# A change to a kernel

A Trainium2 kernel in raw Bass. Each change is traced through the code before it is run; then its result is given, and at the end why.

## The inputs

From the reference program:

~~~python
kernel_name = 'mk_flamingo_gated_d1_seqx_r8_32e749'
~~~

The reference program's inputs, by name, type and shape:

~~~text
x: float32 [16, 256, 128]
ctx_1024: float32 [16, 64, 128]
mask_1x1xSxS2_ik0: int32 [1, 1, 256, 64]
g_xattn: float32 [1]
g_ffn: float32 [1]
L0_xattn_wq: float32 [128, 128]
L0_xattn_bq: float32 [128]
L0_xattn_wk: float32 [128, 128]
L0_xattn_bk: float32 [128]
L0_xattn_wv: float32 [128, 128]
L0_xattn_bv: float32 [128]
L0_xattn_wo: float32 [128, 128]
L0_xattn_bo: float32 [128]
L0_ffn_router_w: float32 [128, 8]
L0_ffn_router_b: float32 [8]
L0_ffn_w1: float32 [8, 128, 1024]
L0_ffn_b1: float32 [8, 1024]
L0_ffn_w2: float32 [8, 512, 128]
L0_ffn_b2: float32 [8, 128]
~~~

## The kernel

This version passes the check below. Parts that the changes do not touch are left out, as marked.

~~~python
from contextlib import ExitStack
import concourse.bass as bass
from concourse import mybir
ALU = mybir.AluOpType
ACT = mybir.ActivationFunctionType
AX = mybir.AxisListType
F32 = mybir.dt.float32
F32R = mybir.dt.float32r
BF16 = mybir.dt.bfloat16
I32 = mybir.dt.int32
P = 128
MASKED = -(2.0 ** 100)
def need(eng, sem, value):
    if isinstance(value, int) and value <= 0:
        return
    eng.wait_ge(sem, value)
def gated_xattn_moe(nc, x, ctx_in, mask, g_xattn, g_ffn, wq, bq, wk, bk, wv, bv, wo, bo,
                    router_w, router_b, w1, b1, w2, b2, out):
    B, S, D = x.shape
    C = ctx_in.shape[1]
    H = 16
    DK = D // H
    E = router_w.shape[1]
    F2 = w1.shape[2]
    F = F2 // 2
    FB = F // P
    TB = S // P
    T = B * TB
    N = B * S
    G = 4
    HG = H // G
    SLOT = P // G
    H2 = H // 2
    PAIRS = H // 2
    SCALE = float(DK) ** -0.5
    EPS = 1e-5
    CH = 4
    CT = T // CH
    NF = 4
    FP = NF // 2
    SG = 4
    KB = B // 2
    ROW = 2 * D + 8
    REGION = N + P
    FT = T + E - 1
    SPARE = FT - T
    ROWS = E * REGION + SPARE * P
    NO_TOKEN = 2 * N
    GT = 4 * TB
    GROUPS = [(0, 3), (3, 6), (6, 9), (9, 11), (11, 13), (13, 16)]
    LAST_GROUP = len(GROUPS) - 1
    EARLY = 3
    ET = GROUPS[EARLY][1] * TB
# ... lines 54 to 56 left out
    for n, (b0, b1_) in enumerate(GROUPS):
        for b in range(b0, b1_):
            routed_by[b] = n
    LATE = B - 4
    logits_at = {b: b + (3 if b < LATE else 2) for b in range(B)}
    choose_at = [logits_at[b_end - 1] for b0, b_end in GROUPS]
    place_at = [n + 1 for n in choose_at]
    choose_at[LAST_GROUP] = place_at[LAST_GROUP] = B + 9
    routed = nc.dram_tensor("routed_rows", (ROWS, ROW), F32, kind="Internal").ap()
    pad_block = routed[E * REGION:E * REGION + P, :].rearrange("(a b) r -> a (b r)", a=16)
    out_rows = out.rearrange("b s d -> (b s) d")
    with ExitStack() as stack:
        def sb(name, shape, dt=F32):
            return stack.enter_context(nc.sbuf_tensor("sb_" + name, shape, dt))
        def sem(name):
            return stack.enter_context(nc.semaphore(name))
        ident = sb("ident", [P, P])
        identb = sb("identb", [P, P], BF16)
        before = sb("before", [P, P], BF16)
# ... lines 76 to 131 left out
        pT = sb("pT", [P, G, 2, S])
        inv = sb("inv", [P, S])
        oT = sb("oT", [P, S])
        hold = sb("hold", [1, 1])
        st2 = sb("st2", [P, TB, 6])
# ... lines 137 to 156 left out
        NR = T1
# ... lines 158 to 182 left out
        def bank(name, n=1):
            return stack.enter_context(nc.psum_tensor("ps_" + name, [P, n * 512], F32))
        psA = bank("A", 2)
        psB = [bank(f"B{g}") for g in range(G)]
        psO = bank("O")
        psY = bank("Y")
        shift_parts = shift[:, :, :].rearrange("p t (g x) -> p t g x", g=G)
# ... lines 190 to 192 left out
        ctx_sem, mask_sem, wk_sem, wv_sem, wqk_sem, w_in, w_big = (
            sem(n) for n in ("ctx_sem", "mask_sem", "wk_sem", "wv_sem", "wqk_sem", "w_in", "w_big"))
        x_in = [sem(f"x_in{c}") for c in range(CH)]
        const_pool, const_dve = sem("const_pool"), sem("const_dve")
        pads_in = sem("pads_in")
        ctx_psum, ctx_evac, ctx_evac1, shift_zero, mask_dve, mask_psum, mask_evac = (
            sem(n) for n in ("ctx_psum", "ctx_evac", "ctx_evac1", "shift_zero", "mask_dve", "mask_psum", "mask_evac"))
        k_psum, k_evac, k4_ready, k8_act, k8_dve = (
            sem(n) for n in ("k_psum", "k_evac", "k4_ready", "k8_act", "k8_dve"))
        one_ready, qm_pool = sem("one_ready"), sem("qm_pool")
        v_psum, v_ready, v_zero, wv_swapped = sem("v_psum"), sem("v_ready"), sem("v_zero"), sem("wv_swapped")
        tanh_done, bv_ready, bo_psum, bo_sum, bo_ready, b1_turned, b1_ready, b2_ready = (
            sem(n) for n in ("tanh_done", "bv_ready", "bo_psum", "bo_sum", "bo_ready", "b1_turned", "b1_ready", "b2_ready"))
        stats_done, rstd_ready, xh_dve, xh_act = (sem(n) for n in ("stats_done", "rstd_ready", "xh_dve", "xh_act"))
        rstd_step, rstd2_step = sem("rstd_step"), sem("rstd2_step")
        t_psum, t_evac, q_psum, q_ready, qm_ready = (
            sem(n) for n in ("t_psum", "t_evac", "q_psum", "q_ready", "qm_ready"))
        a_psum, a_max, shift_hi, shift_ready, shift_psum, sm_ready = (
            sem(n) for n in ("a_psum", "a_max", "shift_hi", "shift_ready", "shift_psum", "sm_ready"))
        b_psum, p_ready, pv_done, inv_ready, o_ready = (
            sem(n) for n in ("b_psum", "p_ready", "pv_done", "inv_ready", "o_ready"))
        wo_psum, xb_ready, x2_ready, st2_done, mv2_ready, rstd2_ready, h_ready = (
            sem(n) for n in ("wo_psum", "xb_ready", "x2_ready", "st2_done", "mv2_ready", "rstd2_ready", "h_ready"))
        sigmoid_set = sem("sigmoid_set")
        t2_psum, t2_evac, lg_psum, lg_ready = (sem(n) for n in ("t2_psum", "t2_evac", "lg_psum", "lg_ready"))
        route_dve, onehot_ready, rank_psum, rank_read, region_ready, pos_ready, scattered = (
            sem(n) for n in ("route_dve", "onehot_ready", "rank_psum", "rank_read", "region_ready", "pos_ready", "scattered"))
        table_dve, table1_ready, table_ready, pad_ready, padded = (
            sem(n) for n in ("table_dve", "table1_ready", "table_ready", "pad_ready", "padded"))
        scattered1, w1_act = sem("scattered1"), sem("w1_act")
        row_in = [sem(f"row_in{k}") for k in range(NR)]
        stored = [sem(f"stored{k}") for k in range(NR)]
        fo_ready = [sem(f"fo_ready{k}") for k in range(NR)]
        fx_psum, fx_ready, w1_ready, g_psum, a_psum2, sig_ready, hid_ready, y_psum, res_ready = (
            sem(n) for n in ("fx_psum", "fx_ready", "w1_ready", "g_psum", "a_psum2", "sig_ready", "hid_ready", "y_psum",
                             "res_ready"))
        W_IN = 8 * 16
        W_PARTS = 4
        W_BIG = (2 * W_PARTS + 1) * 16
        IDENT = 2
        CONSTANTS = 14
        FIRST = -1
        def streamed(b):
            return NF <= b < B
        def turned_by(b):
            return FP + b - NF + 1
        def in_pair(b):
            return b // 2 + 1 if b < NF else turned_by(b)
        def up_bank(k):
            return (psA[:, 0:512], psB[3][:, :])[k]
        def gate_bank(k):
            return (psA[:, 512:1024], psB[2][:, :])[k]
        def turn2_bank(b):
            return psB[1] if b < B - 2 else psB[0]
        def rank_bank(n):
            return psB[2] if n < LAST_GROUP else psB[0]
        def has(b):
            return 0 <= b < B
# ... lines 251 to 280 left out
            def fetch(u, k):
                need(sp, stored[k], 16 * u)
                r = sp.value_load(tile_row[0:1, bass.ds(NR * u + k, 1)], min_val=0, max_val=ROWS - P)
                sp.dma_start(fr[:, k, :], routed[bass.ds(r, P), :]).then_inc(row_in[k], 16)
# ... lines 285 to 300 left out
        def _(pool):
# ... lines 302 to 323 left out
            def rstd(c):
                t0, t1 = c * SG, (c + 1) * SG
                pool.wait_ge(stats_done, 2 * t1)
                need(pool, rstd_ready, 2 * c)
                pool.tensor_scalar(neg1[:, 0:SG], mv1[:, t0:t1, 0], -1.0, None, ALU.mult).then_inc(rstd_step, 1)
                pool.tensor_scalar(ve1[:, 0:SG], mv1[:, t0:t1, 1], EPS, None, ALU.add).then_inc(rstd_step, 1)
                pool.wait_ge(rstd_step, 2 * c + 2)
                pool.tensor_tensor(rstd1[:, t0:t1], ve1[:, 0:SG], minus_half[:, 0:SG], ALU.pow).then_inc(rstd_ready, 1)
                pool.wait_ge(rstd_ready, 2 * c + 1)
                pool.tensor_tensor(nmr1[:, t0:t1], neg1[:, 0:SG], rstd1[:, t0:t1], ALU.mult).then_inc(rstd_ready, 1)
            def add_bias(b):
                pool.wait_ge(bo_ready, 1)
                pool.wait_ge(t_psum, in_pair(b))
                pool.tensor_tensor(xr[:, b * TB:(b + 1) * TB, 0:D], xr[:, b * TB:(b + 1) * TB, 0:D],
                                   bo_g[:, None, :].to_broadcast([P, TB, D]), ALU.add).then_inc(xb_ready, 1)
            def queries(b):
                pool.wait_ge(q_ready, in_pair(b))
                pool.tensor_copy(qm[:, b, :], qT[:, b, :]).then_inc(qm_pool, 1)
            def scatter(t):
                b = t // TB
                pool.wait_ge(pos_ready, routed_by[b] + 1)
                pool.wait_ge(h_ready, t + 1)
                pool.indirect_dma_start(
                    routed[:, :], bass.IndirectOffsetOnAxis(ap=pos[:, t:t + 1], axis=0),
                    xr[:, t, :], None, bounds_check=ROWS - 1, oob_is_err=True)\
                    .then_inc(scattered1 if t < ET else scattered, 16)
            def rstd_2(b):
                par = b % 2
                pool.wait_ge(mv2_ready, TB * (b + 1))
                need(pool, h_ready, TB * (b - 1))
                need(pool, rstd2_ready, 2 * b)
                pool.tensor_scalar(neg2[:, :], mv2[:, par, :, 0], -1.0, None, ALU.mult).then_inc(rstd2_step, 1)
                pool.tensor_scalar(ve2[:, :], mv2[:, par, :, 1], EPS, None, ALU.add).then_inc(rstd2_step, 1)
                pool.wait_ge(rstd2_step, 2 * b + 2)
                pool.tensor_tensor(rstd2[:, par, :], ve2[:, :], minus_half[:, 0:TB], ALU.pow).then_inc(rstd2_ready, 1)
                pool.wait_ge(rstd2_ready, 2 * b + 1)
                pool.tensor_tensor(nmr2[:, par, :], neg2[:, :], rstd2[:, par, :], ALU.mult).then_inc(rstd2_ready, 1)
            for c in range(4):
                rstd(c)
# ... lines 363 to 365 left out
            for i in range(0, B):
                room = 3 if i in (B - 4, B - 3) else 2
                if i < B - 1 and sent < ready:
                    pool.wait_ge(b_psum, G * (i + 1))
                    scatter(sent)
                    sent += 1
# ... lines 372 to 377 left out
                if i == B - 1:
                    pool.wait_ge(p_ready, G * (B - 1) + 1)
                while sent < ready and room:
                    scatter(sent)
# ... lines 382 to 399 left out
            def residual(t):
                e = pool.value_load(tile_expert[0:1, t:t + 1], min_val=0, max_val=E - 1)
                k = t % NR
                pool.wait_ge(row_in[k], 16 * (t // NR + 1))
                pool.tensor_tensor(fr[:, k, 0:D], fr[:, k, 0:D],
                                   b2_g[:, bass.ds(e, 1), :].rearrange("p o d -> p (o d)"), ALU.add).then_inc(res_ready, 1)
            def store(t):
                u, k = t // NR, t % NR
                pool.wait_ge(fo_ready[k], u + 1)
                pool.indirect_dma_start(
                    out_rows, bass.IndirectOffsetOnAxis(ap=fr[:, k, 2 * D:2 * D + 1].bitcast(I32), axis=0),
                    fo[:, k, :], None, bounds_check=N - 1, oob_is_err=False).then_inc(stored[k], 16)
# ... lines 412 to 441 left out
        def _(act):
# ... lines 443 to 446 left out
            def values_in(c):
                act.wait_ge(v_psum, c + 1)
                act.wait_ge(v_zero, 1)
                for half in range(2):
                    r0 = C * half
                    act.activation(v_st[r0:r0 + C, 4 * c:4 * c + 4, :, 16:48]
                                   .rearrange("p b g (k h d) -> p (b g) k h d", h=2, d=DK)[:, :, :, half, :],
                                   psB[c][r0:r0 + C, :].rearrange("p (n k h d) -> p n k h d", k=2, h=2, d=DK)
                                   [:, :, :, half, :], ACT.Copy).then_inc(v_ready, 1)
            def normalize(j):
                act.wait_ge(rstd_ready, 2 * (j + 1))
                for k in range(1, 4, 2):
                    t = 4 * j + k
                    act.activation(xh[:, j % 2, k, :], xr[:, t, 0:D], ACT.Identity, bias=nmr1[:, t:t + 1],
                                   scale=rstd1[:, t:t + 1]).then_inc(xh_act, 1)
            def normalize_rows(b):
                act.wait_ge(rstd_ready, 2 * (b * TB // SG + 1))
                act.wait_ge(t_psum, turned_by(b) - 2)
                for k in range(TB):
                    t = TB * b + k
                    act.activation(xh[:, b % 2, k, :], xr[:, t, 0:D], ACT.Identity, bias=nmr1[:, t:t + 1],
                                   scale=rstd1[:, t:t + 1]).then_inc(xh_act, 1)
            def turn_out(j):
                act.wait_ge(t_psum, j + 1)
                act.activation(turned[:, j % 2, :], (psO, psY)[j % 2][:, :], ACT.Copy).then_inc(t_evac, 1)
            def rows_out(b):
                act.wait_ge(t_psum, turned_by(b))
                act.wait_ge(q_psum, turned_by(b) - 2)
                act.activation(turned[:, b % 2, 0:S], psB[1][:, S:2 * S], ACT.Copy).then_inc(t_evac, 1)
            def queries(j):
                act.wait_ge(q_psum, j + 1)
                act.activation(qT[:, 2 * j:2 * j + 2, :].rearrange("p b s -> p (b s)"),
                               (psA, psO)[j % 2][:, 0:512], ACT.Identity, bias=b_q[:, 0:1]).then_inc(q_ready, 1)
            def queries_out(b):
                act.wait_ge(q_psum, turned_by(b))
                act.activation(qT[:, b, :], psB[0][:, S:2 * S], ACT.Identity, bias=b_q[:, 0:1]).then_inc(q_ready, 1)
            def keys(c):
                act.wait_ge(k_psum, c + 1)
                act.activation(kT[:, KB * c:KB * c + KB, :].rearrange("p b c -> p (b c)"), psA[:, c * 512:(c + 1) * 512],
                               ACT.Identity, bias=b_k[:, 0:1]).then_inc(k_evac, 1)
            def keys8(c, h):
                act.wait_ge(k_evac, c + 1)
                act.wait_ge(const_dve, 4)
                act.activation(k8[:, KB * c:KB * c + KB, h, :], kT[:, KB * c:KB * c + KB, :], ACT.Copy,
                               scale=head8[:, h:h + 1]).then_inc(k8_act, 1)
# ... lines 492 to 515 left out
            def exps(i):
                need(act, pv_done, i)
                if i == 0:
                    act.wait_ge(k4_ready, 2 * HG)
                    act.wait_ge(k8_dve, H2)
                for g in range(G):
                    act.wait_ge(b_psum, G * i + g + 1)
                    act.activation(pT[:, g, :, :].rearrange("p a s -> p (a s)"), psB[g][:, :], ACT.Exp, scale=SCALE)\
                        .then_inc(p_ready, 1)
            def norm2(b):
                par = b % 2
                act.wait_ge(rstd2_ready, 2 * b + 2)
                for k in range(TB):
                    t = TB * b + k
                    act.activation(xr[:, t, D:2 * D], xr[:, t, 0:D], ACT.Identity, bias=nmr2[:, par, k:k + 1],
                                   scale=rstd2[:, par, k:k + 1]).then_inc(h_ready, 1)
            def logits_out(b):
                act.wait_ge(lg_psum, b + 1)
                if streamed(logits_at[b] + 3):
                    act.wait_ge(q_psum, turned_by(logits_at[b] + 3))
                act.activation(lg_raw[:, TB * b:TB * (b + 1), :].rearrange("p t e -> p (t e)"), psB[0][:, 0:TB * E], ACT.Copy)\
                    .then_inc(lg_ready, 1)
            def turn2_out(b):
                act.wait_ge(t2_psum, b + 1)
                need(act, lg_psum, b - 1)
                if streamed(b + 6):
                    act.wait_ge(t_psum, turned_by(b + 6))
                act.activation(h2T[:, b % 2, :], turn2_bank(b)[:, 0:S], ACT.Copy).then_inc(t2_evac, 1)
            def shifts(b):
                act.wait_ge(shift_psum, b + 1)
                need(act, b_psum, G * (b - 1))
                act.activation(sm[:, b % 2, :], psY16[:, 0:S], ACT.Copy).then_inc(sm_ready, 1)
# ... lines 548 to 566 left out
            def weights(t):
                k = t % 2
                e = act.value_load(tile_expert[0:1, t:t + 1], min_val=0, max_val=E - 1)
                need(act, a_psum2, t - 1)
                act.activation(w_1s[:, k, 0:F], w_1[:, bass.ds(e, 1), 0:F].rearrange("p o f -> p (o f)"), ACT.Copy)\
                    .then_inc(w1_act, 1)
            def rows(t):
                k = t % 2
                act.wait_ge(fx_psum, t + 1)
                need(act, a_psum2, t - 1)
                act.activation(fxT[:, k, :], psB[1][:, 0:P], ACT.Copy).then_inc(fx_ready, 1)
            def gates_of(t):
                k = t % 2
                e = act.value_load(tile_expert[0:1, t:t + 1], min_val=0, max_val=E - 1)
                act.wait_ge(g_psum, t + 1)
                for f in range(FB):
                    act.activation(sig[:, k, f * P:(f + 1) * P], gate_bank(k)[:, f * P:(f + 1) * P], ACT.Sigmoid,
                                   bias=b1T[:, bass.ds(e, 1), FB + f:FB + f + 1].rearrange("p o f -> p (o f)"))\
                        .then_inc(sig_ready, 1)
# ... lines 586 to 618 left out
        def _(dve):
# ... lines 620 to 648 left out
            dve.tensor_copy(ctxT[:, 0:8, :, :],
                            psO[:, :].rearrange("p (b c) -> p b c", b=8)[:, :, None, :].to_broadcast([P, 8, 2, C])).then_inc(ctx_evac, 1)
            dve.wait_ge(mask_sem, 16)
            dve.tensor_scalar(mask_b[:, :, :, :], mask_i[:, :, None, :].to_broadcast([P, TB, 2, C]), 0.0, MASKED,
                              ALU.is_equal, ALU.mult).then_inc(mask_dve, 1)
            def statistics(c):
                t0, t1 = c * SG, (c + 1) * SG
                dve.wait_ge(x_in[t0 // CT], 16)
                need(dve, stats_done, 2 * t0)
                for t in range(t0, t1):
                    dve.bn_stats(stats[:, t - t0, :], xr[:, t, 0:D]).then_inc(stats_done, 1)
                dve.wait_ge(stats_done, t0 + t1)
                for t in range(t0, t1):
                    dve.bn_aggr(mv1[:, t, :], stats[:, t - t0, :]).then_inc(stats_done, 1)
            def queries(j):
                dve.wait_ge(q_ready, j + 1)
                dve.tensor_copy(qm[:, 2 * j:2 * j + 2, :], qT[:, 2 * j:2 * j + 2, :]).then_inc(qm_ready, 1)
            def normalize(j):
                dve.wait_ge(rstd_ready, 2 * j + 1)
                for k in range(0, 4, 2):
                    t = 4 * j + k
                    dve.tensor_scalar(xh[:, j % 2, k, :], xr[:, t, 0:D], mv1[:, t, 0:1], rstd1[:, t:t + 1],
                                      ALU.subtract, ALU.mult).then_inc(xh_dve, 1)
            def keys4(c, h):
                dve.wait_ge(k_evac, c + 1)
                dve.tensor_scalar(k4[:, KB * c:KB * c + KB, h, :], kT[:, KB * c:KB * c + KB, :], head4[:, h:h + 1], None,
                                  ALU.mult).then_inc(k4_ready, 1)
            def keys8(c, h):
                dve.wait_ge(k_evac, c + 1)
                dve.tensor_scalar(k8[:, KB * c:KB * c + KB, h, :], kT[:, KB * c:KB * c + KB, :], head8[:, h:h + 1], None,
                                  ALU.mult).then_inc(k8_dve, 1)
            statistics(0)
            dve.wait_ge(wv_sem, 16)
# ... lines 682 to 698 left out
            queries(0)
            keys4(1, 0)
            def biases():
                dve.wait_ge(w_in, W_IN)
                dve.tensor_copy(b_vb[:, :], b_v[:, 0:1].to_broadcast([P, P])).then_inc(bv_ready, 1)
            def output_bias():
                dve.wait_ge(bo_psum, 1)
                dve.tensor_tensor(bo_g[:, :], psO[:, P:2 * P], b_o[:, :], ALU.add).then_inc(bo_sum, 1)
                dve.tensor_copy(b1T[:, :, :].rearrange("p e k -> p (e k)"), psO[:, 0:E * F2 // P])\
                    .then_inc(b1_ready, 1)
                dve.wait_ge(bo_sum, 1)
                dve.wait_ge(tanh_done, 1)
                dve.tensor_scalar(bo_g[:, :], bo_g[:, :], tanh_g[:, 0:1], None, ALU.mult).then_inc(bo_ready, 1)
            dve.wait_ge(const_dve, 12)
            def invert(b):
                dve.wait_ge(pv_done, b + 1)
                need(dve, o_ready, b)
                dve.reciprocal(inv[:, :], psO[:, S:2 * S]).then_inc(inv_ready, 1)
                dve.wait_ge(inv_ready, b + 1)
                need(dve, wo_psum, b)
                dve.tensor_tensor(oT[:, :], psO[:, 0:S], inv[:, :], ALU.mult).then_inc(o_ready, 1)
            def maximum(b, t):
                dve.wait_ge(a_psum, TB * b + t + 1)
                dve.tensor_reduce(top[:, b % 2, t, :], psA[:, :].rearrange("p (h k) -> p h k", k=C), AX.X,
                                  ALU.max).then_inc(a_max, 1)
            def add_residual(b):
                dve.wait_ge(wo_psum, b + 1)
                dve.wait_ge(xb_ready, b + 1)
                dve.scalar_tensor_tensor(out=xr[:, TB * b:TB * (b + 1), 0:D],
                                         in0=psY[:, 0:S].rearrange("p (t d) -> p t d", d=D),
                                         scalar=tanh_g[:, 0:1], in1=xr[:, TB * b:TB * (b + 1), 0:D],
                                         op0=ALU.mult, op1=ALU.add).then_inc(x2_ready, 1)
            def statistics2(b):
                dve.wait_ge(x2_ready, b + 1)
                for k in range(TB):
                    dve.bn_stats(st2[:, k, :], xr[:, TB * b + k, 0:D]).then_inc(st2_done, 1)
            def moments2(b):
                dve.wait_ge(st2_done, TB * (b + 1))
                need(dve, rstd2_ready, 2 * (b - 1))
                for k in range(TB):
                    dve.bn_aggr(mv2[:, b % 2, k, :], st2[:, k, :]).then_inc(mv2_ready, 1)
            def shift_high(b):
                dve.wait_ge(a_max, TB * (b + 1))
                need(dve, shift_psum, b)
                if b == 0:
                    dve.wait_ge(shift_zero, 1)
                dve.tensor_scalar(shift_parts[:, :, :, 0:HG], tops[:, b % 2, :, :, :], -1.0, None, ALU.mult)\
                    .then_inc(shift_hi, 1)
            def shift_low(b):
                dve.wait_ge(shift_hi, b + 1)
                dve.scalar_tensor_tensor(out=shift_parts[:, :, :, HG:2 * HG], in0=tops[:, b % 2, :, :, :], scalar=-1.0,
                                         in1=shift_parts[:, :, :, 0:HG], op0=ALU.mult, op1=ALU.subtract)\
                    .then_inc(shift_ready, 1)
            def choose(n):
                b0, b_end = GROUPS[n]
                t0, t1 = b0 * TB, b_end * TB
                nt = t1 - t0
                r = 7 * n
                dve.wait_ge(lg_ready, b_end)
                dve.tensor_tensor(lg[:, 0:nt, :], lg_raw[:, t0:t1, :], b_r[:, None, :].to_broadcast([P, nt, E]), ALU.add)\
                    .then_inc(route_dve, 1)
                dve.wait_ge(route_dve, r + 1)
                dve.tensor_reduce(lmax[:, 0:nt], lg[:, 0:nt, :], AX.X, ALU.max).then_inc(route_dve, 1)
                dve.wait_ge(route_dve, r + 2)
                dve.tensor_tensor(leq[:, 0:nt, :], lg[:, 0:nt, :], lmax[:, 0:nt, None].to_broadcast([P, nt, E]),
                                  ALU.is_equal).then_inc(route_dve, 1)
                dve.wait_ge(route_dve, r + 3)
                dve.tensor_tensor(lrev[:, 0:nt, :], leq[:, 0:nt, :], rev_expert[:, None, :].to_broadcast([P, nt, E]),
                                  ALU.mult).then_inc(route_dve, 1)
                dve.wait_ge(route_dve, r + 4)
                dve.tensor_reduce(lbest[:, 0:nt], lrev[:, 0:nt, :], AX.X, ALU.max).then_inc(route_dve, 1)
                dve.wait_ge(route_dve, r + 5)
                dve.tensor_tensor(onehot[:, t0:t1, :], lrev[:, 0:nt, :], lbest[:, 0:nt, None].to_broadcast([P, nt, E]),
                                  ALU.is_equal).then_inc(onehot_ready, 1)
            def place(n):
                b0, b_end = GROUPS[n]
                t0, t1 = b0 * TB, b_end * TB
                nt = t1 - t0
                r = 7 * n
                dve.wait_ge(rank_psum, n + 1)
                need(dve, region_ready, n)
                dve.tensor_tensor(slot[:, 0:nt, :], rank_bank(n)[:, 0:nt * E].rearrange("p (t e) -> p t e", e=E),
                                  region0[:, None, :].to_broadcast([P, nt, E]), ALU.add).then_inc(route_dve, 1)
                dve.wait_ge(route_dve, r + 6)
                dve.tensor_tensor(region0[:, :], rank_bank(n)[:, nt * E:(nt + 1) * E], region0[:, :], ALU.add)\
                    .then_inc(region_ready, 1)
                dve.tensor_tensor(slot1[:, 0:nt, :], slot[:, 0:nt, :], onehot[:, t0:t1, :], ALU.mult).then_inc(route_dve, 1)
                dve.wait_ge(route_dve, r + 7)
                with nc.allow_low_precision(reason="row numbers: integers below 2**24"):
                    dve.tensor_reduce(pos[:, t0:t1], slot1[:, 0:nt, :], AX.X, ALU.add).then_inc(pos_ready, 1)
            for i in range(FIRST, B - 1):
                if has(i - 1):
                    invert(i - 1)
                if has(i + 1):
                    maximum(i + 1, 0)
                if i == FIRST:
                    queries(1)
                    biases()
                if i == 0:
                    output_bias()
                    statistics(3)
                if has(i - 1):
                    add_residual(i - 1)
                    statistics2(i - 1)
                    moments2(i - 1)
                for n, (b0, b_end) in enumerate(GROUPS):
                    if place_at[n] == i:
                        place(n)
                if has(i + 1):
                    maximum(i + 1, 1)
                if has(i + 1):
                    shift_high(i + 1)
                    shift_low(i + 1)
                if i == FIRST:
                    for h in range(1, HG):
                        keys4(1, h)
                    for h in range(HG, H2):
                        keys8(1, h)
                if 0 <= i < 4:
                    statistics(4 + i)
                for n, (b0, b_end) in enumerate(GROUPS):
                    if choose_at[n] == i:
                        choose(n)
            chain = [0]
            def link(ins):
                chain[0] += 1
                ins.then_inc(table_dve, 1)
                dve.wait_ge(table_dve, chain[0])
            def first_table():
                link(dve.tensor_tensor(count_i, region0[0:1, :], region_first[0:1, :], ALU.subtract))
                link(dve.tensor_scalar(count_i, count_i, -P, None, ALU.bitwise_and))
                link(dve.tensor_copy(full, count_i))
                link(dve.tensor_tensor_scan(cum, full, zero_e[:, :], 0.0, ALU.add, ALU.add))
                link(dve.tensor_scalar(jump, full, -1.0, float(REGION), ALU.mult, ALU.add))
                link(dve.tensor_tensor(past[:, 0:T1, :], tile_0[:, 0:T1, :], cum[:, None, :].to_broadcast([1, T1, E]), ALU.is_ge))
                link(dve.tensor_tensor(jumps[:, 0:T1, :], past[:, 0:T1, :], jump[:, None, :].to_broadcast([1, T1, E]), ALU.mult))
                with nc.allow_low_precision(reason="expert numbers: integers below 8"):
                    dve.tensor_reduce(tile_expert[:, 0:T1], past[:, 0:T1, :], AX.X, ALU.add).then_inc(table1_ready, 1)
                link(dve.tensor_reduce(r_sum[:, 0:T1], jumps[:, 0:T1, :], AX.X, ALU.add))
                dve.tensor_tensor(tile_row[:, 0:T1], tile_0[:, 0:T1, 0], r_sum[:, 0:T1], ALU.add).then_inc(table1_ready, 1)
            def tiles_taken():
                link(dve.tensor_tensor(part, full, cum, ALU.subtract))
                link(dve.tensor_scalar(part, part, float(T1 * P), 0.0, ALU.add, ALU.max))
                dve.memset(taken[:, E:E + 1], 0.0).then_inc(table_dve, 1)
                chain[0] += 1
                link(dve.tensor_tensor(taken[:, 0:E], part, full, ALU.min))
                link(dve.tensor_tensor(step_e, taken[:, 1:E + 1], taken[:, 0:E], ALU.subtract))
                link(dve.tensor_scalar(step_e, step_e, float(REGION), None, ALU.add))
            def tiles_left():
                link(dve.scalar_tensor_tensor(out=count_i, in0=region0[0:1, :], scalar=float(P - 1), in1=region_first[0:1, :],
                                              op0=ALU.add, op1=ALU.subtract))
                link(dve.tensor_scalar(count_i, count_i, -P, None, ALU.bitwise_and))
                link(dve.tensor_tensor(full, count_i, taken[:, 0:E], ALU.subtract))
                link(dve.tensor_tensor_scan(cum2, full, zero_e[:, :], 0.0, ALU.add, ALU.add))
                link(dve.tensor_tensor(jump2, step_e, full, ALU.subtract))
            def second_table():
                link(dve.tensor_tensor(past[:, :, :], tile_0[:, :, :], cum2[:, None, :].to_broadcast([1, T2, E]), ALU.is_ge))
                link(dve.tensor_tensor(jumps[:, :, :], past[:, :, :], jump2[:, None, :].to_broadcast([1, T2, E]), ALU.mult))
                link(dve.tensor_reduce(e_sum, past[:, :, :], AX.X, ALU.add))
            def second_rows():
                link(dve.tensor_reduce(r_sum, jumps[:, :, :], AX.X, ALU.add))
                dve.tensor_scalar(tile_expert[:, T1:FT], e_sum, float(E - 1), None, ALU.min).then_inc(table_ready, 1)
                dve.scalar_tensor_tensor(out=tile_row[:, T1:FT], in0=r_sum, scalar=taken[:, 0:1], in1=tile_0[:, :, 0],
                                         op0=ALU.add, op1=ALU.add).then_inc(table_ready, 1)
            def expert(t):
                return dve.value_load(tile_expert[0:1, t:t + 1], min_val=0, max_val=E - 1)
            def weights(t, e):
                k = t % 2
                f0 = F if t < T1 else 0
                need(dve, a_psum2, t - 1)
                dve.tensor_copy(w_1s[:, k, f0:], w_1[:, bass.ds(e, 1), f0:].rearrange("p o f -> p (o f)"))\
                    .then_inc(w1_ready, 1)
            def gate(t):
                k = t % 2
                e = dve.value_load(tile_expert[0:1, t:t + 1], min_val=0, max_val=E - 1)
                dve.wait_ge(a_psum2, t + 1)
                need(dve, y_psum, t - 1)
                for f in range(FB):
                    dve.wait_ge(sig_ready, FB * t + f + 1)
                    dve.scalar_tensor_tensor(
                        out=hid[:, k, f * P:(f + 1) * P], in0=up_bank(k)[:, f * P:(f + 1) * P],
                        scalar=b1T[:, bass.ds(e, 1), f:f + 1].rearrange("p o f -> p (o f)"),
                        in1=sig[:, k, f * P:(f + 1) * P], op0=ALU.add, op1=ALU.mult).then_inc(hid_ready, 1)
            def finish(t):
                k = t % NR
                dve.wait_ge(y_psum, t + 1)
                dve.wait_ge(res_ready, t + 1)
                need(dve, stored[k], 16 * (t // NR))
                dve.scalar_tensor_tensor(out=fo[:, k, :], in0=(psO, psY)[t % 2][:, 0:D], scalar=tanh_g[:, 1:2],
                                         in1=fr[:, k, 0:D], op0=ALU.mult, op1=ALU.add).then_inc(fo_ready[k], 1)
            invert(B - 2)
            first_table()
# ... lines 891 to 896 left out
            moments2(B - 2)
            place(LAST_GROUP - 1)
            invert(B - 1)
            gate(0)
            coming = expert(2)
            for t in range(FT):
# ... lines 903 to 915 left out
                if t == 4:
                    choose(LAST_GROUP)
                if t == 5:
                    place(LAST_GROUP)
                    dve.wait_ge(region_ready, LAST_GROUP + 1)
                    dve.tensor_copy(pad_i[:, :], region0[0:1, :]).then_inc(pad_ready, 1)
# ... lines 922 to 929 left out
        def _(pe):
# ... lines 931 to 936 left out
            def project_keys(c):
                pe.wait_ge((ctx_evac, ctx_evac1)[c], 1)
                pe.matmul(psA[:, c * 512:(c + 1) * 512], w_k[:, :], ctxT[:, 8 * c:8 * c + 8, 0, :],
                          start=True, stop=True).then_inc(k_psum, 1)
# ... lines 941 to 949 left out
            def turn_in(j):
                pe.wait_ge(xh_dve, 2 * (j + 1))
                pe.wait_ge(xh_act, 2 * (j + 1))
                for k in range(4):
                    last = pe.transpose((psO, psY)[j % 2][:, k * P:(k + 1) * P], xh[:, j % 2, k, :], ident[:, :])
                last.then_inc(t_psum, 1)
            def project(j):
                pe.wait_ge(t_evac, j + 1)
                pe.wait_ge(k_evac, 1)
                pe.matmul((psA, psO)[j % 2][:, 0:512], w_q[:, :], turned[:, j % 2, :], start=True, stop=True)\
                    .then_inc(q_psum, 1)
            def project_values(c):
                if c == 0:
                    pe.wait_ge(wv_swapped, 2)
                if c == 3:
                    pe.wait_ge(mask_evac, 1)
                for k in range(4):
                    last = pe.matmul(psB[c][:, k * D:(k + 1) * D], ctxT[:, 4 * c + k, :, :].rearrange("p r c -> p (r c)"),
                                     w_vp[:, :], start=True, stop=True)
                last.then_inc(v_psum, 1)
            def biases():
                pe.wait_ge(w_in, W_IN)
                pe.wait_ge(bv_ready, 1)
                pe.wait_ge(q_ready, FP)
                pe.transpose(psO[:, 0:E * F2 // P], b1_in_rows[:, :], ident[0:E * F2 // P, 0:E * F2 // P])
                pe.matmul(psO[:, P:2 * P], b_vb[:, :], w_o[:, :], start=True, stop=True).then_inc(bo_psum, 1)
            def turn_rows(b):
                pe.wait_ge(xh_act, 2 * turned_by(b))
                pe.wait_ge(p_ready, G * (b - 4) + 2)
                for k in range(TB):
                    last = pe.transpose(psB[1][:, S + k * P:S + (k + 1) * P], xh[:, b % 2, k, :], ident[:, :])
                last.then_inc(t_psum, 1)
            def project_rows(b):
                pe.wait_ge(t_evac, turned_by(b))
                pe.wait_ge(p_ready, G * (b - 3) + 1)
                pe.matmul(psB[0][:, S:2 * S], w_q[:, :], turned[:, b % 2, 0:S], start=True, stop=True).then_inc(q_psum, 1)
            def maxima(b, t):
# ... lines 987 to 993 left out
                for hf in range(2):
                    r = slice(C * hf, C * hf + C)
                    pe.matmul(psA[:, hf * 512:(hf + 1) * 512], qm[r, b, t * P:(t + 1) * P],
                              k8[r, b, :, :].rearrange("p h k -> p (h k)"), start=True, stop=False,
                              tile_position=(C * hf, 0))
                for hf in range(2):
                    r = slice(C * hf, C * hf + C)
                    last = pe.matmul(psA[:, hf * 512:(hf + 1) * 512], maskT[r, t * P:(t + 1) * P],
                                     identb[r, None, C * hf:C * hf + C].to_broadcast([C, H2, C]), start=False, stop=True,
                                     tile_position=(C * hf, 0))
                last.then_inc(a_psum, 1)
            def scores(b):
                need(pe, p_ready, G * b)
                need(pe, lg_ready, sum(at < b for at in logits_at.values()))
                need(pe, t2_evac, b - 2)
                need(pe, region_ready, sum(at < b for at in place_at))
                if b == 0:
                    pe.wait_ge(v_ready, 8)
# ... lines 1012 to 1017 left out
                for k in range(2):
                    for g in (3, 0, 2, 1):
                        r = slice(SLOT * g, SLOT * g + SLOT)
                        pe.matmul(psB[g][:, k * S:(k + 1) * S], k4[r, b, 2 * k:2 * k + 2, :].rearrange("p h k -> p (h k)"),
                                  qT[r, b, :], start=(k == 0), stop=False, tile_position=(SLOT * g, 0),
                                  skip_group_check=True)
            def masks(b):
                for g in range(G):
                    r = slice(C * (g % 2), C * (g % 2) + C)
                    pe.matmul(psB[g][:, :], key_cols[r, :], maskT[r, None, :].to_broadcast([C, 2, S]), start=False, stop=False,
                              tile_position=(C * (g % 2), 0), skip_group_check=True)
            def subtract_maxima(b):
                pe.wait_ge(sm_ready, b + 1)
                for k in range(2):
                    for g in range(G):
                        r = slice(SLOT * g, SLOT * g + SLOT)
                        last = pe.matmul(psB[g][:, k * S:(k + 1) * S], shift_cols[r, k, :], sm[r, b % 2, :], start=False,
                                         stop=(k == 1), tile_position=(SLOT * g, 0), skip_group_check=True)
                        if k == 1:
                            last.then_inc(b_psum, 1)
            def values(b, c):
                pe.wait_ge(p_ready, G * (b + 1))
                need(pe, o_ready, b)
                if b == 0:
                    pe.wait_ge(one_ready, 5)
                    pe.wait_ge(bo_sum, 1)
                    pe.wait_ge(b1_ready, 1)
                for k in range(2):
                    for g in range(G):
                        c0 = 32 - 32 * k
                        kept = (v_st[:, b, g, c0:c0 + 32], v_one[:, c0:c0 + 32])[c]
                        last = pe.matmul(psO[SLOT * g:SLOT * g + SLOT, c * S:(c + 1) * S], kept, pT[:, g, k, :],
                                         start=(k == 0), stop=(k == 1), tile_position=(0, SLOT * g))
                return last
            def output(b):
                pe.wait_ge(o_ready, b + 1)
                need(pe, sm_ready, min(b + 2, B))
                if b == B - 1:
                    pe.wait_ge(x2_ready, b)
                for t in range(TB):
                    last = pe.matmul(psY[:, t * D:(t + 1) * D], oT[:, t * P:(t + 1) * P], w_o[:, :], start=True, stop=True)
                last.then_inc(wo_psum, 1)
            def turn2(b):
                pe.wait_ge(h_ready, TB * (b + 1))
                need(pe, p_ready, min(G * (b + 2) + 2, G * B))
                if b >= B - 2:
                    pe.wait_ge(lg_ready, b)
                for k in range(TB):
                    last = pe.transpose(turn2_bank(b)[:, k * P:(k + 1) * P], xr[:, TB * b + k, D:2 * D], ident[:, :])
                last.then_inc(t2_psum, 1)
            def logits(b):
                pe.wait_ge(t2_evac, b + 1)
                need(pe, p_ready, min(G * logits_at[b] + 1, G * B))
                need(pe, lg_ready, b)
                for k in range(TB):
                    last = pe.matmul(psB[0][:, k * E:(k + 1) * E], h2T[:, b % 2, k * P:(k + 1) * P], w_r[:, :],
                                     start=True, stop=True)
                last.then_inc(lg_psum, 1)
            def ranks(n):
                b0, b_end = GROUPS[n]
                t0, t1 = b0 * TB, b_end * TB
                nt = t1 - t0
                pe.wait_ge(onehot_ready, n + 1)
                need(pe, region_ready, n)
                need(pe, p_ready, min(G * place_at[n] + 3, G * B))
                if n == LAST_GROUP:
                    pe.wait_ge(lg_ready, B)
                pe.matmul(rank_bank(n)[:, 0:nt * E], before[:, :], onehot[:, t0:t1, :], start=True, stop=False,
                          skip_group_check=True)
                for k in range(nt):
                    w = nt - k
                    last = pe.matmul(rank_bank(n)[:, (k + 1) * E:(nt + 1) * E], ones_b[:, :],
                                     onehot[:, t0 + k:t0 + k + 1, :].to_broadcast([P, w, E]), start=False, stop=(k == nt - 1),
                                     skip_group_check=True)
                last.then_inc(rank_psum, 1)
            def shifts(b):
                pe.wait_ge(shift_ready, b + 1)
                need(pe, x2_ready, b - 1)
                for t in range(TB):
                    last = pe.transpose(psY16[:, t * P:(t + 1) * P], shift[:, t, :], identb[:, :])
                last.then_inc(shift_psum, 1)
            def spins(n, into):
                for k in range(n):
                    pe.matmul(into[:, 0:512], identb[:, :], identb[:, None, :].to_broadcast([P, 4, P]), start=True, stop=True)
# ... lines 1102 to 1115 left out
            for i in range(FIRST, B):
                if has(i):
                    subtract_maxima(i)
                if has(i - 1):
                    output(i - 1)
                if has(i - 3) and logits_at[i - 3] == i:
                    logits(i - 3)
                if streamed(i + 3):
                    project_rows(i + 3)
                if has(i - 2):
                    turn2(i - 2)
                if streamed(i + 4):
                    turn_rows(i + 4)
                if has(i + 1):
                    maxima(i + 1, 1)
                for n, (b0, b_end) in enumerate(GROUPS):
                    if place_at[n] == i:
                        ranks(n)
                if has(i):
                    values(i, 1)
                    values(i, 0).then_inc(pv_done, 1)
                if has(i - 2) and logits_at[i - 2] == i:
                    logits(i - 2)
                if has(i + 1):
                    scores(i + 1)
                    masks(i + 1)
                    shifts(i + 1)
                if i == FIRST:
                    biases()
                if has(i + 2):
                    maxima(i + 2, 0)
            pe.wait_ge(table1_ready, 2)
            pe.wait_ge(w_big, W_BIG)
            def turn(t):
                j = t % NR
                pe.wait_ge(row_in[j], 16 * (t // NR + 1))
                need(pe, fx_ready, t)
                if t == 0:
                    pe.wait_ge(t2_evac, B - 2)
                pe.transpose(psB[1][:, 0:P], fr[:, j, D:2 * D], ident[:, :]).then_inc(fx_psum, 1)
# ... lines 1156 to 1159 left out
                pe.wait_ge(w1_act, min(t + 1, T1))
                need(pe, hid_ready, FB * (t - 1))
                if t == 0:
                    pe.wait_ge(a_max, TB * B)
                if t == 1:
                    pe.wait_ge(region_ready, LAST_GROUP)
                for c, done in ((1, g_psum), (0, a_psum2)):
                    for f in range(FB):
                        o = c * F + f * P
                        last = pe.matmul((up_bank, gate_bank)[c](k)[:, f * P:(f + 1) * P], w_1s[:, k, o:o + P], fxT[:, k, :], start=True, stop=True)
                    last.then_inc(done, 1)
            def down(t):
                k = t % 2
                e = pe.value_load(tile_expert[0:1, t:t + 1], min_val=0, max_val=E - 1)
                if t == 0:
                    pe.wait_ge(o_ready, B)
                if t == 1:
                    pe.wait_ge(x2_ready, B)
                if t >= 2:
                    pe.wait_ge(fo_ready[(t - 2) % NR], (t - 2) // NR + 1)
                for f in range(FB):
                    pe.wait_ge(hid_ready, FB * t + f + 1)
                    last = pe.matmul((psO, psY)[k][:, 0:D], hid[:, k, f * P:(f + 1) * P],
                                     w_2[:, bass.ds(e, 1), f:f + 1, :], start=(f == 0), stop=(f == FB - 1))
                last.then_inc(y_psum, 1)
            pe.wait_ge(a_max, TB * B)
            spins(10, psA)
            turn(0)
            turn(1)
            up(0)
            for t in range(FT):
# ... lines 1191 to 1209 left out
_INS = ['x', 'ctx_1024', 'mask_1x1xSxS2_ik0', 'g_xattn', 'g_ffn', 'L0_xattn_wq', 'L0_xattn_bq', 'L0_xattn_wk',
        'L0_xattn_bk', 'L0_xattn_wv', 'L0_xattn_bv', 'L0_xattn_wo', 'L0_xattn_bo', 'L0_ffn_router_w',
        'L0_ffn_router_b', 'L0_ffn_w1', 'L0_ffn_b1', 'L0_ffn_w2', 'L0_ffn_b2']
def kernel(**inputs):
# ... lines 1214 to 1219 left out
    for name in _INS:
        a = _np.ascontiguousarray(inputs[name])
        arrays[f"in_{name}_dram"] = a
        args.append(nc.dram_tensor(f"in_{name}_dram", a.shape, _mybir.dt.from_np(a.dtype), kind="ExternalInput").ap())
    shape = inputs['x'].shape
    out = nc.dram_tensor("out_0_dram", shape, _mybir.dt.float32, kind="ExternalOutput").ap()
# ... lines 1226 to 1229 left out
~~~

## The check

Each version is built for the chip and then run in the instruction-level simulator with its race detector on. The run must end, and the outputs must be finite and agree with the reference within bounds. A version can fail by a data race, a semaphore race, a deadlock, NaN or inf, wrong values, a read of memory that it has not written, or a refusal by the build. The simulator fills memory that was never written with NaN and refuses most reads of bytes that still belong to an earlier tile. The race detector takes semaphore waits and drains, with what follows from them, as order. Queue order serves between TensorE's matmuls and transposes, except in the row-tile case below; on another engine it does not order a compute instruction's write after an earlier compute instruction's read, whatever the distance. It also counts as data races, when nothing orders them, two engines on one PSUM bank and 32-partition quadrant, reads included; two matmuls from different row tiles of one tiling mode into one bank and quadrant; and two Pool instructions in which different Q7 cores both read or both write the same 16 partitions, the cores being counted from each operand's start partition. A wait on an engine's compute instruction covers its earlier compute instructions. Most reads of SBUF or PSUM bytes last written under another tensor's name are refused, padding included.

## Change 1, to the kernel above

~~~diff
--- before.py
+++ after.py
@@ -712,11 +712,13 @@
             dve.wait_ge(const_dve, 12)
             def invert(b):
                 dve.wait_ge(pv_done, b + 1)
-                need(dve, o_ready, b)
-                dve.reciprocal(inv[:, :], psO[:, S:2 * S]).then_inc(inv_ready, 1)
-                dve.wait_ge(inv_ready, b + 1)
-                need(dve, wo_psum, b)
-                dve.tensor_tensor(oT[:, :], psO[:, 0:S], inv[:, :], ALU.mult).then_inc(o_ready, 1)
+                need(dve, o_ready, TB * b)
+                for t in range(TB):
+                    q = slice(t * P, (t + 1) * P)
+                    dve.reciprocal(inv[:, q], psO[:, S + t * P:S + (t + 1) * P]).then_inc(inv_ready, 1)
+                    dve.wait_ge(inv_ready, TB * b + t + 1)
+                    need(dve, wo_psum, b)
+                    dve.tensor_tensor(oT[:, q], psO[:, q], inv[:, q], ALU.mult).then_inc(o_ready, 1)
             def maximum(b, t):
                 dve.wait_ge(a_psum, TB * b + t + 1)
                 dve.tensor_reduce(top[:, b % 2, t, :], psA[:, :].rearrange("p (h k) -> p h k", k=C), AX.X,
@@ -802,13 +804,16 @@
                     statistics2(i - 1)
                     moments2(i - 1)
                 for n, (b0, b_end) in enumerate(GROUPS):
-                    if place_at[n] == i:
-                        place(n)
+                    if choose_at[n] == i and b_end <= LATE:
+                        choose(n)
                 if has(i + 1):
                     maximum(i + 1, 1)
                 if has(i + 1):
                     shift_high(i + 1)
                     shift_low(i + 1)
+                for n, (b0, b_end) in enumerate(GROUPS):
+                    if place_at[n] == i:
+                        place(n)
                 if i == FIRST:
                     for h in range(1, HG):
                         keys4(1, h)
@@ -817,7 +822,7 @@
                 if 0 <= i < 4:
                     statistics(4 + i)
                 for n, (b0, b_end) in enumerate(GROUPS):
-                    if choose_at[n] == i:
+                    if choose_at[n] == i and b_end > LATE:
                         choose(n)
             chain = [0]
             def link(ins):
@@ -1037,7 +1042,7 @@
                             last.then_inc(b_psum, 1)
             def values(b, c):
                 pe.wait_ge(p_ready, G * (b + 1))
-                need(pe, o_ready, b)
+                need(pe, o_ready, TB * b)
                 if b == 0:
                     pe.wait_ge(one_ready, 5)
                     pe.wait_ge(bo_sum, 1)
@@ -1050,11 +1055,11 @@
                                          start=(k == 0), stop=(k == 1), tile_position=(0, SLOT * g))
                 return last
             def output(b):
-                pe.wait_ge(o_ready, b + 1)
                 need(pe, sm_ready, min(b + 2, B))
                 if b == B - 1:
                     pe.wait_ge(x2_ready, b)
                 for t in range(TB):
+                    pe.wait_ge(o_ready, TB * b + t + 1)
                     last = pe.matmul(psY[:, t * D:(t + 1) * D], oT[:, t * P:(t + 1) * P], w_o[:, :], start=True, stop=True)
                 last.then_inc(wo_psum, 1)
             def turn2(b):
@@ -1172,7 +1177,7 @@
                 k = t % 2
                 e = pe.value_load(tile_expert[0:1, t:t + 1], min_val=0, max_val=E - 1)
                 if t == 0:
-                    pe.wait_ge(o_ready, B)
+                    pe.wait_ge(o_ready, TB * B)
                 if t == 1:
                     pe.wait_ge(x2_ready, B)
                 if t >= 2:
~~~

### Trace

1. The hunks, in order.
- Hunk 1, DVE `invert(b)`: the reciprocal and multiply are split into TB pieces of P columns. It touches `psO`, `inv`, `oT`, `inv_ready`, `o_ready` (now TB increments per batch), `pv_done`, `wo_psum`.
- Hunks 2 and 3, DVE main loop: `choose(n)` for `b_end <= LATE` moves before `maximum(i + 1, 1)`; `place(n)` moves after `shift_low(i + 1)`; late groups keep `choose` at the end. They touch `route_dve`, `lg_ready`, `onehot_ready`, `rank_psum`, `region_ready`, `psB[2]`, `psA`.
- Hunk 4, PE `values`: waits `o_ready >= TB * b`.
- Hunk 5, PE `output`: the `o_ready` wait moves inside the `t` loop, value `TB * b + t + 1`. It touches `oT`, `psY`.
- Hunk 6, PE `down(0)`: waits `o_ready >= TB * B`.

2. Constants. GROUPS ends at 16, so B = 16 and LATE = 12. `psO[:, S:2 * S]` lies in one bank of 512 columns, and `maximum` is called with t = 0, 1, so TB = 2 and S = 256. `logits_at[b]` is b + 3 below 12 and b + 2 from 12. `choose_at` = [5, 8, 11, 13, 14, 25] and `place_at` = [6, 9, 12, 14, 15, 25]. Groups 0 to 3 (b_end 3, 6, 9, 11) choose early; group 4 (b_end 13) chooses at the end of trip 14.

3. Counts in `invert`. For b = 0, `inv_ready` waits are 1, 2 and `o_ready` ends at 2. For b = 7 the waits are 15, 16 and the entry wait is `o_ready >= 14`. For b = 15 the waits are 31, 32 and `o_ready` ends at 32, which `down(0)` awaits as `TB * B`. `values(b)` awaits 2b, the end of `invert(b - 1)`. All four printed uses are rescaled. Other uses could sit in left-out lines of kernel, maxima and scores.

4. Does a new piece race on `inv` or `oT`? The reciprocal of piece t writes `inv[:, q]`, last read by the multiply of batch b − 1; `need(dve, o_ready, TB * b)` covers both of those multiplies. Piece 1's reciprocal writes columns 128:256 while piece 0's multiply reads 0:128, which are disjoint. The multiply writes `oT[:, q]`, last read by `output(b - 1)`, whose final matmul raises `wo_psum` to b; `need(dve, wo_psum, b)` closes that. Each instruction has one PSUM input, as the Trainium skill's page "PSUM — Partial Sum Buffer" requires of VectorE.

5. Does the finer `output` collide in PSUM? Its t = 0 matmul starts at `o_ready >= 2b + 1`, reads `oT[:, 0:128]` and writes `psY`. DVE is then reading `psO`, another bank. The next PE write of `psO` is `values(b + 1)`, or `down(0)` for b = 15, behind `o_ready >= 2b + 2`.

6. Earlier users of `psY` before `output(b)`. ACT's `shifts(b + 1)` read is covered by `need(pe, sm_ready, min(b + 2, B))`. DVE's `add_residual(b - 1)` read is covered through PE `shifts(b + 1)`, issued earlier, which waits `x2_ready >= b`. For b = 15 there is no such call, and `pe.wait_ge(x2_ready, b)` stands in. These waits are unchanged and precede the loop.

7. Can the early `choose` deadlock? At DVE trip 5, `choose(0)` waits `lg_ready >= 3`. That needs `logits(2)` in PE trip 5, which follows `output(4)`. `output(4)` needs `o_ready >= 10` from `invert(4)`, at the head of DVE trip 5, and `sm_ready >= 6` from `shift_low(5)` in DVE trip 4. `logits_out(2)` also waits `q_psum >= turned_by(8)`, from `project_rows(8)`, directly after `logits(2)` and before `maxima(6, 1)`. Nothing on that chain needs `maximum(6, 1)` or `shift_low(6)`, provided ACT issues `logits_out(2)` before `shifts(6)`. ACT's loop is left out. Trips 8 and 11 have the same shape; in trip 13, `streamed(16)` is false and only `lg_psum >= 11` counts. Group 4 would differ, since `logits(12)` comes after `maxima(15, 1)` and `values(14)`, and the `b_end > LATE` test keeps it last.

8. Can the later `place` deadlock? At DVE trip 6, `place(0)` waits `rank_psum >= 1`. PE trip 6 runs `maxima(7, 1)`, then `ranks(0)`, which needs `onehot_ready >= 1` from trip 5 and `p_ready >= 27`. PE `scores(7)` then waits `region_ready >= sum(at < 7)` = 1, raised inside `place(0)`. Before it, DVE runs `maximum(7, 1)`, which needs only `maxima(7, 1)`; `shift_high(7)`, which needs `shift_psum >= 7` from PE trip 5; and `shift_low(7)`. PE `shifts(7)`, after `scores(7)`, finds `shift_ready >= 8` already raised. No cycle forms at trips 6, 9, 12 or 14.

9. `route_dve` order, the point most exposed. `choose(n)` adds 5 and `place(n)` adds 2, with `r = 7 * n`, so the order must be choose(n), place(n), choose(n + 1). New order: choose 0 (trip 5), place 0 (6), choose 1 (8), place 1 (9), choose 2 (11), place 2 (12), choose 3 (13), place 3 (14, middle), choose 4 (14, end). Trip 14 is the only one holding both. Had `choose(4)` moved early, it would precede `place(3)` and break the count; b_end = 13 > 12 keeps it behind. `place(3)` brings the count to 28, and `choose(4)` waits 29 to 33. `place(4)` follows the loop.

10. `psB[2]` around `place`. PE writes it in `ranks(n)`; DVE reads it after `rank_psum >= n + 1`; the next PE write, `scores(i + 1)`, waits `region_ready`, raised by the second and last PSUM read, which covers the first. ACT's read of that bank for batch i ends at `p_ready = 4i + 3`, before `ranks`. The other writers in the trip use `psB[0]`, `psB[1]`, `psA`, `psO`, `psY`. Moving `place` leaves all these edges intact.

11. Reuse of the `choose` scratch. `choose(n)` rewrites `lg`, `lmax`, `leq`, `lrev`, `lbest`. The last reads of `lrev` and `lbest` are in the instruction raising `onehot_ready` to n. DVE's `place(n - 1)` waits `rank_psum >= n`, and `ranks(n - 1)` waited `onehot_ready >= n`. By step 9, `place(n - 1)` still precedes `choose(n)`, so the order holds.

12. Was `first_table` or `statistics2` leaning on a wait that changed? `first_table` reads `region0`, written in `place(3)` by the instruction raising `region_ready`. `place(3)` then waits `route_dve >= 28`, raised by the later `slot1` instruction, which covers that write. `statistics2(b)` rewrites `st2`, read by `moments2(b - 1)`; it follows `invert(b)`, whose `inv_ready` wait covers all earlier DVE work. `maximum(i + 1, 0)` rewriting `top` follows a `shift_hi` wait and that same `inv_ready` wait.

13. Pool `scatter` waits `pos_ready`, now raised later within the same trip. Its schedule is partly left out. A cycle would need `maximum(i + 1, 1)` or the shifts to depend on Pool work queued behind that scatter; the printed `maxima` lines show no such wait, and its wait lines are left out.

14. Weighing. No printed line gives a race, a miscount or a cycle. The riskiest new accesses are the early `output` matmul on `oT[:, 0:128]`, closed by `pe.wait_ge(o_ready, TB * b + t + 1)`, and the `route_dve` order in trip 14, closed by `b_end > LATE`. The remaining risk is a deadlock through the left-out ACT and Pool orders. The forecast is a pass.

Verdict before the run: it passes the check (chance of passing: 77 in 100).

### Result

The version passed the check. It also gave the right result on a Trainium2 chip.

## Why change 1 passed

A near version failed with a data race:

~~~text
PsumBankConflict: PSUM bank conflict (core 0): DVE READ(ps_O) and the earlier PE WRITE(ps_O) both use PSUM bank 6, partitions 0-31, and nothing orders them: the earlier instruction is PE instruction #93 and engine DVE is only synchronized with PE instructions through #88.
Prior Instruction I-8002 :  PE Matmult out=[dt.float32@ps_O_set:[[512, 32], [1, 256]]] in=[dt.float32@sb_pT_set+256:[[2048, 128], [1, 256]], dt.float32@sb_v_st_set:[[4096, 128], [1, 32]]] start_tensor_calc=False stop_tensor_calc=True tile_size=(128, 32) tile_position=(0, 0) 
[cut]
~~~

From that version to this one:

~~~diff
--- before.py
+++ after.py
@@ -210,6 +210,6 @@
         a_psum, a_max, shift_hi, shift_ready, shift_psum, sm_ready = (
             sem(n) for n in ("a_psum", "a_max", "shift_hi", "shift_ready", "shift_psum", "sm_ready"))
-        b_psum, p_ready, den_done, pv_done, inv_ready, o_ready = (
-            sem(n) for n in ("b_psum", "p_ready", "den_done", "pv_done", "inv_ready", "o_ready"))
+        b_psum, p_ready, pv_done, inv_ready, o_ready = (
+            sem(n) for n in ("b_psum", "p_ready", "pv_done", "inv_ready", "o_ready"))
         wo_psum, xb_ready, x2_ready, st2_done, mv2_ready, rstd2_ready, h_ready = (
             sem(n) for n in ("wo_psum", "xb_ready", "x2_ready", "st2_done", "mv2_ready", "rstd2_ready", "h_ready"))
@@ -712,5 +712,5 @@
             dve.wait_ge(const_dve, 12)
             def invert(b):
-                dve.wait_ge(den_done, b + 1)
+                dve.wait_ge(pv_done, b + 1)
                 need(dve, o_ready, TB * b)
                 for t in range(TB):
@@ -718,5 +718,4 @@
                     dve.reciprocal(inv[:, q], psO[:, S + t * P:S + (t + 1) * P]).then_inc(inv_ready, 1)
                     dve.wait_ge(inv_ready, TB * b + t + 1)
-                    dve.wait_ge(pv_done, b + 1)
                     need(dve, wo_psum, b)
                     dve.tensor_tensor(oT[:, q], psO[:, q], inv[:, q], ALU.mult).then_inc(o_ready, 1)
@@ -1139,5 +1138,5 @@
                         ranks(n)
                 if has(i):
-                    values(i, 1).then_inc(den_done, 1)
+                    values(i, 1)
                     values(i, 0).then_inc(pv_done, 1)
                 if has(i - 2) and logits_at[i - 2] == i:
~~~

The split `invert(b)` could most easily have broken on `psO`. The denominators in `psO[:, S:2 * S]` and the numerators in `psO[:, 0:S]` fill one 512-column bank. The line that keeps it right is `dve.wait_ge(pv_done, b + 1)` at the head of `invert`. `pv_done` rises on the last matmul of `values(i, 0)`, issued after `values(i, 1)`, so both reads of every piece follow all sixteen PE writes.

The near version opened with `dve.wait_ge(den_done, b + 1)`, raised by `values(i, 1)`, and moved the `pv_done` wait behind the reciprocal. The message names a DVE read of `ps_O` against PE instruction #93, with DVE synchronized only through #88. That matmul, I-8002, reads `v_st` with `stop_tensor_calc=True` at tile position (0, 0): it is the `k = 1`, `g = 0` matmul of `values(b, 0)`, the fifth after #88. The DVE side of the message is cut, but the first reciprocal is the only read of `psO` between the `den_done` wait and the `pv_done` wait.

The rule comes from the message and from the Trainium skill's page "PSUM — Partial Sum Buffer": two engines collide on one bank and quadrant even at disjoint columns.

In the other direction, `need(pe, o_ready, TB * b)` holds the next `values` back until both multiplies finish. `b_end > LATE` keeps `choose(4)` behind `place(3)` on `route_dve`.

The trace in hindsight. The forecast was right. Steps 3, 5 and 9 decided it: the rescaled `o_ready` counts, the guard on the next `psO` write, and the `route_dve` order in trip 14. Those steps hold on recount. One sentence of step 10 is false as written: its list of the banks that the trip's other writers use leaves out `subtract_maxima(i)` and `masks(i + 1)`, which also write `psB[2]` and `psB[3]`. The conclusion stands, since the first lies before the `p_ready` wait of `ranks` and the second after the `region_ready` wait of `scores`.

The trace listed `pv_done` in step 1 but never tested it as the guard between PE writes and DVE reads of the `psO` bank, which is where the near version broke; step 14 named other places as riskiest.

Steps 3, 7 and 13 rested on left-out lines: other `o_ready` uses, ACT's issue order, and Pool's schedule with the waits of `maxima`. The pass settles those doubts for these inputs, and the chip run also ended correctly.

To carry over. When a PSUM evacuation is split into pieces or started earlier, check that its first read waits for the last PE write into the whole bank and quadrant, not only into the columns it reads, and that every wait on the rescaled semaphore is recounted.
